# A change to a kernel

A Trainium2 kernel in raw Bass. Each change is traced through the code before it is run; then its result is given, and at the end why.

## The inputs

From the reference program:

~~~python
kernel_name = 'mk_seq_postln_d1_jaxref_r4_7d7797'
_drawn_inputs = setup_inputs
def setup_inputs(seed: int=0):
    np.random.seed(seed)
    _w = jnp.asarray
    def _L0_attn_setup():
        import jax, jax.numpy as jnp
        import numpy as np
        EMBED_DIM = 256
        NUM_HEADS = 16
        BLOCK_SIZE = 128
        GLOBAL_EVERY = 24
        def make_block_sparse_mask(seq_len):
            bi = jnp.arange(seq_len) // BLOCK_SIZE
            is_global = bi % GLOBAL_EVERY == 0
            allowed = (bi[:, None] == bi[None, :]) | is_global[:, None] | is_global[None, :]
            return jnp.where(allowed, 0.0, -jnp.inf).astype(jnp.float32)
        key = jax.random.key(seed)
        k_x, k_w, k_wo = jax.random.split(key, 3)
        B, L, D = (1, 1024, EMBED_DIM)
        x = jax.random.normal(k_x, (B, L, D), dtype=jnp.float32)
        w_qkv = jax.random.normal(k_w, (3 * D, D), dtype=jnp.float32) * 0.02
        b_qkv = jnp.zeros((3 * D,), dtype=jnp.float32)
        w_out = jax.random.normal(k_wo, (D, D), dtype=jnp.float32) * 0.02
        b_out = jnp.zeros((D,), dtype=jnp.float32)
        return {'x': x, 'w_qkv': w_qkv, 'b_qkv': b_qkv, 'w_out': w_out, 'b_out': b_out}
    _L0_attn_in = _L0_attn_setup()
    def _L0_ffn_setup():
        import jax, jax.numpy as jnp
        import numpy as np
        B, S, D = (4, 128, 256)
        E, K, H = (64, 8, 64)
        ES, HS = (2, 512)
        key = jax.random.key(seed)
        ks = jax.random.split(key, 8)
        scale = 0.02
        rn = lambda k, shape, s: jax.random.normal(k, shape, jnp.float32) * s
        return {'x': rn(ks[0], (B, S, D), 1.0), 'router_w': rn(ks[1], (D, E), scale), 'router_b': jnp.zeros((E,), jnp.float32), 'w1': rn(ks[2], (E, D, H), scale), 'b1': jnp.zeros((E, H), jnp.float32), 'w2': rn(ks[3], (E, H, D), scale), 'b2': jnp.zeros((E, D), jnp.float32), 'sw1': rn(ks[4], (ES, D, HS), scale), 'sb1': jnp.zeros((ES, HS), jnp.float32), 'sw2': rn(ks[5], (ES, HS, D), scale), 'sb2': jnp.zeros((ES, D), jnp.float32)}
    _L0_ffn_in = _L0_ffn_setup()
    _d = {'L0_attn_x': _L0_attn_in['x'], 'L0_attn_w_qkv': _L0_attn_in['w_qkv'], 'L0_attn_b_qkv': _L0_attn_in['b_qkv'], 'L0_attn_w_out': _L0_attn_in['w_out'], 'L0_attn_b_out': _L0_attn_in['b_out'], 'L0_ffn_router_w': _L0_ffn_in['router_w'], 'L0_ffn_router_b': _L0_ffn_in['router_b'], 'L0_ffn_w1': _L0_ffn_in['w1'], 'L0_ffn_b1': _L0_ffn_in['b1'], 'L0_ffn_w2': _L0_ffn_in['w2'], 'L0_ffn_b2': _L0_ffn_in['b2'], 'L0_ffn_sw1': _L0_ffn_in['sw1'], 'L0_ffn_sb1': _L0_ffn_in['sb1'], 'L0_ffn_sw2': _L0_ffn_in['sw2'], 'L0_ffn_sb2': _L0_ffn_in['sb2']}
    _x0 = _d['L0_attn_x']
    _d['L0_attn_x'] = jax.random.normal(jax.random.fold_in(jax.random.key(seed), 1), (4, 1024, 256), dtype=_x0.dtype)
    del _x0
    return _d
def setup_inputs(seed=0):
    import zlib
    import numpy as np
    out = dict(_drawn_inputs(seed))
    spreads = {'L0_attn_b_qkv': (0.0, 0.1),
     'L0_attn_b_out': (0.0, 0.1),
     'L0_ffn_router_b': (0.0, 0.401),
     'L0_ffn_b1': (0.0, 0.8),
     'L0_ffn_b2': (0.0, 0.1),
     'L0_ffn_sb1': (0.0, 0.1),
     'L0_ffn_sb2': (0.0, 0.1)}
    factors = {'L0_attn_w_qkv': 8.0, 'L0_ffn_w1': 6.144, 'L0_ffn_w2': 5.796}
    for name, (base, spread) in spreads.items():
        noise = np.random.default_rng([zlib.crc32(name.encode()), seed]).standard_normal(out[name].shape)
        drawn = base * np.exp(spread * noise) if base else spread * noise
        out[name] = jnp.asarray(drawn.astype(out[name].dtype))
    for name, factor in factors.items():
        out[name] = (out[name] * factor).astype(out[name].dtype)
    return out
~~~

## The kernel

This version passes the check below. Parts that the changes do not touch are left out, as marked.

~~~python
import concourse.bass as bass
from concourse import mybir
from contextlib import ExitStack
def post_ln_block_kernel(
    nc: bass.Bass,
    x: bass.AP,
    w_qkv: bass.AP,
    b_qkv: bass.AP,
    w_out: bass.AP,
    b_out: bass.AP,
    router_w: bass.AP,
    router_b: bass.AP,
    w1: bass.AP,
    b1: bass.AP,
    w2: bass.AP,
    b2: bass.AP,
    sw1: bass.AP,
    sb1: bass.AP,
    sw2: bass.AP,
    sb2: bass.AP,
    out: bass.AP,
):
# ... lines 23 to 26 left out
    B, L, D = x.shape
    NH, HD = 16, 16
    TB = 128
    NB = L // TB
    KD = D // 128
# ... lines 32 to 38 stand in the diff
    GT = 512
    NG = L // GT
    GB = GT // TB
    EPS = 1e-5
    SX, SW, SQ, SC = 2.0**6, 2.0**8, 2.0**5, 2.0**4
    SROW = 2.0**10
    UNITS = [None, None] + [list(range(i, min(i + 2, NB))) for i in range(1, NB, 2)]
    NU = len(UNITS)
    SLOT = [0, 1, 2, 0]
    NSLOT = 3
    BEFORE = [SLOT[:q].count(SLOT[q]) for q in range(NQ)]
    PERB = [SLOT.count(s) for s in range(NSLOT)]
# ... lines 51 to 57 stand in the diff
    xt = x.rearrange("b (t p) d -> b p t d", p=TB)
    ot = out.rearrange("b (t p) d -> b p t d", p=TB)
    ctx = ExitStack()
    with ctx:
        def sb(name, shape, dt=f32):
# ... lines 63 to 85 left out
        gate = kq[:, 3072:4096].rearrange("p (t e) -> p t e", t=NB)
# ... lines 87 to 89 left out
        work = sb("work", [128, 5120])
        pt = [work[:, 2048 * r:2048 * r + 2048].rearrange("p (g n) -> p g n", g=4) for r in range(2)]
        hs_ = [work[:, 512 * r:512 * r + 512] for r in range(2)]
        hc = [work[:, 1024 + 512 * r:1536 + 512 * r] for r in range(4)]
        hh = [work[:, 3072 + 256 * r:3328 + 256 * r].bitcast(f16) for r in range(4)]
        hl = [work[:, 4096 + 256 * r:4352 + 256 * r].bitcast(f16) for r in range(4)]
# ... lines 96 to 98 left out
        browraw = work[0:NC + 6, 2560:2688]
        sbraw = work[:, 2688:2944]
        w1h, w1l = sb("w1h", [128, KD, HID], f16), sb("w1l", [128, KD, HID], f16)
# ... lines 102 to 104 left out
        b2h, b2l = sb("b2h", [128, D], f16), sb("b2l", [128, D], f16)
# ... lines 106 to 108 left out
        sel = sb("sel", [128, NR, 128], f16)
        cwt = sb("cwt", [128, L], f16)
        ident = sb("ident", [128, 128])
# ... lines 112 to 114 left out
        mx = sb("mx", [128, 4, NB])
        mrh, mrl = sb("mrh", [32, TB], f16), sb("mrl", [32, TB], f16)
# ... lines 117 to 125 left out
        ps = ctx.enter_context(nc.psum_tensor("ps", [128, 8, 512], f32))
        OUT0 = 6
        s_first = sem("projection_weights_loaded")
# ... lines 129 to 151 left out
        s_row = [sem(f"max_rows_loaded{s}") for s in range(NSLOT)]
        s_ring, s_free = sem("ring_filled"), sem("ring_read")
        s_mx = sem("maxima_ready")
        s_mrh = sem("max_rows_high")
# ... lines 156 to 161 left out
        s_z, s_bs, s_ba = sem("ln1_sum_ready"), sem("ln1_stats"), sem("ln1_mean_var")
# ... lines 163 to 168 left out
        s_gt, s_cwh, s_cwl = sem("gates_transposed"), sem("gates_high"), sem("gates_low")
        s_u, s_cwb = sem("hidden_ready"), sem("gates_spread")
        s_silu, s_hc = sem("silu_done"), sem("hidden_gated")
        s_hh, s_hl = sem("hidden_high"), sem("hidden_low")
        s_dn = sem("down_done")
        s_ofree = sem("output_banks_free")
        s_z2, s_bs2, s_ba2 = sem("ln2_sum_ready"), sem("ln2_stats"), sem("ln2_mean_var")
# ... lines 176 to 178 left out
        s_top, s_gate = sem("top8_steps"), sem("gates_ready")
        NR_ROUTER = 6
        block = ctx.enter_context(nc.Block())
        def blocks(ap, i):
            return ap.rearrange("p (a c) -> p a c", c=TB)[:, 0:i + 1:i, :]
        def place(pos):
            return pos // 2, pos % 2
        def ring_after_rows(q):
            return (q + 1) * (MU + 1) + 2 * max(0, q - 1)
        def first_weights(eng, j):
            w = w_qkv[0:2 * D, :].rearrange("(j t c f) d -> j t f c d", j=2, t=4, c=2)
            for t in range(4):
                eng.dma_start(wraw[32 * t:32 * t + 32, 2 * j:2 * j + 2, :], w[j, t, :, :, :]).then_inc(s_first, 16)
            bias = b_qkv[0:2 * D].rearrange("(j t c f) -> j c t f", j=2, t=4, c=2)
            eng.dma_start(browraw[NC + 2 * j:NC + 2 * j + 2, :].rearrange("c (t f) -> c t f", t=4), bias[j])\
               .then_inc(s_first, 16)
        @block.sync
        def _(sp):
# ... lines 197 to 204 stand in the diff
            sp.dma_start(rraw, router_w.rearrange("(k p) e -> p k e", p=128)).then_inc(s_small, 16)
            for r in range(2):
                sp.dma_start(b2raw[E * r:E * r + E, :], b2).then_inc(s_small, 16)
            sp.wait_ge(s_init, 2 * NSLOT + 1)
            sp.wait_ge(s_slot2, 1)
            for slot in range(NSLOT):
                for e in range(2):
                    for j in range(2):
                        row = 96 + e + 2 * j
                        sp.dma_start(ks[slot][row:row + 1, 2 * e:2 * e + 2, :]
                                     .rearrange("p a (t c) -> p (a t) c", c=TB),
                                     srow[0:1, :].unsqueeze(1).to_broadcast([1, 2 * NB, TB]))\
                          .then_inc(s_rows, 16)
            def apart(signal, value):
                value = sp.to_reg(value)
                sp.wait_ge(s_init, 2 * NSLOT + 1)
                sp.wait_ge(signal, value)
            def stack_k(q):
                slot = SLOT[q]
                for e in range(2):
                    src = slice(32 * q + 16 * e, 32 * q + 16 * e + 16)
                    for r, part in enumerate((kh, kl, kh)):
                        rows = slice(32 * r + 16 * e, 32 * r + 16 * e + 16)
# ... lines 228 to 245 left out
            def rest(b):
                for q in range(NQ):
# ... lines 248 to 250 left out
                    for j, part in enumerate((mrh, mrl)):
                        sp.dma_start(qs[slot][96 + 2 * j:98 + 2 * j, :, :], part[:, :]).then_inc(s_row[slot], 16)
                    if q == 1:
                        sp.wait_ge(s_st, b * NQ * STEPS + STEPS)
                        stack_k(3)
                        stack_q(3)
            def store(b):
                for g in range(NG):
                    sp.wait_ge(s_n2, b * NB + (g + 1) * GB)
                    sp.dma_start(ot[b, :, g * GB:g * GB + GB, :] if isinstance(b, int) else
                                 ot[bass.ds(b, 1), :, g * GB:g * GB + GB, :].rearrange("o p t d -> (o p) t d"),
                                 y[:, g * GB:g * GB + GB, :]).then_inc(s_out, 16)
            front(0)
            with sp.Fori(0, B - 1) as b:
                rest(b)
                front(b + 1)
                store(b)
            rest(B - 1)
            store(B - 1)
            sp.wait_ge(s_rows, 4 * NSLOT * 16)
# ... lines 271 to 286 stand in the diff
            def load_x(dst, b, done):
                pool.dma_start(dst[:, :, :], xt[b] if isinstance(b, int) else
                               xt[bass.ds(b, 1)].rearrange("o p t d -> (o p) t d")).then_inc(done, 16)
            def load_piece(n):
                kind, i, j = PIECES[n]
                dst = raw[n % 2]
                if kind == "w1":
                    pool.dma_start(dst.rearrange("p (e h) -> p e h", h=HE),
                                   w1[j:j + 16, 128 * i:128 * i + 128, :].rearrange("e p h -> p e h"))\
                        .then_inc(s_raw[n % 2], 16)
                elif kind == "sw1":
                    pool.dma_start(dst.rearrange("p (e h) -> p e h", h=HS),
                                   sw1[:, 128 * i:128 * i + 128, :].rearrange("e p h -> p e h"))\
                        .then_inc(s_raw[n % 2], 16)
                else:
                    src = w2r if kind == "w2" else sw2r
# ... lines 303 to 307 left out
            pool.memset(ident[:, :], 0.0).then_inc(s_setup, 1)
            pool.memset(sel[:, :, :], 0.0).then_inc(s_setup, 1)
# ... lines 310 to 318 left out
            for n in range(len(PIECES)):
                high, low = split_target(*PIECES[n])
# ... lines 321 to 354 left out
        def _(act):
# ... lines 356 to 368 left out
            for k in range(3):
                cols = slice((0, NC, NC + 4)[k], (NC, NC + 4, NC + 6)[k])
# ... lines 371 to 376 left out
            def front(b):
                high_parts(tokh, s_xt, b * 4, s_xh, SX)
                for n in range(8):
# ... lines 380 to 383 left out
                    act.activation(proj[n % 2], ps[:, 4 + n % 4, :], ACT.Identity,
                                   bias=bcol[:, NC + j:NC + j + 1], scale=SQ / (SX * SW)).then_inc(s_q32, 1)
            def normalized(dst, first, last, done):
                for t in range(first, last):
                    act.activation(dst[:, t, :], dst[:, t, :], ACT.Identity, bias=nmr[:, t:t + 1],
                                   scale=rstd[:, t:t + 1]).then_inc(done, 1)
# ... lines 390 to 393 left out
                normalized(y, 0, NB, s_n2)
            def rest(b, more):
                for n in range(4):
                    act.wait_ge(s_prj, b * 12 + 8 + n + 1)
                    act.activation(vs[:, 2 * n:2 * n + 2, :, 0:HD].rearrange("p t h d -> p (t h) d"),
# ... lines 399 to 406 stand in the diff
                            w = 512 if UNITS[u] is None else 256 * len(UNITS[u])
                            act.wait_ge(s_st, b * NQ * STEPS + n + 1)
                            if unit >= 2:
                                act.wait_ge(s_pv, b * NQ * NU + unit - 1)
                            act.activation(pt[unit % 2][:, 2 * hp:2 * hp + 2, 0:w],
                                           ps[:, 2 + 2 * (n % 2):4 + 2 * (n % 2), 0:w], ACT.Exp,
                                           scale=HD**-0.5 / SQ**2).then_inc(s_exp, 1)
# ... lines 414 to 426 stand in the diff
                       .then_inc(s_ah, 1)
                for half in range(2):
                    act.wait_ge(s_var, b * 2 + half + 1)
                    act.activation(std[:, 4 * half:4 * half + 4], mv[:, 4 * half:4 * half + 4, 1], ACT.Sqrt)\
                       .then_inc(s_std, 1)
                    act.wait_ge(s_nm, b * 2 + half + 1)
                    normalized(y, 4 * half, 4 * half + 4, s_y)
# ... lines 434 to 458 stand in the diff
                        act.activation(hh[j % 4], hc[j % 4], ACT.Copy).then_inc(s_hh, 1)
                    else:
                        act.wait_ge(s_silu, fi * NC + c + 1)
# ... lines 462 to 475 stand in the diff
                            silu(g + 1, 0, 0)
                        high(g, c, c)
            front(0)
            with act.Fori(0, B - 1) as b:
                rest(b, True)
# ... lines 481 to 485 left out
        def _(dve):
# ... lines 487 to 495 left out
            def low_parts(dst, high, high_done, base, done, scale):
                for n in range(4):
                    k, half = n % 2, n // 2
                    cols = slice(512 * half, 512 * half + 512)
# ... lines 500 to 511 left out
            for k in range(KD):
                dve.scalar_tensor_tensor(repl[:, k, :], zero[:, :], bcol[:, NC + 4 + k:NC + 5 + k], reph[:, k, :],
                                         ALU.add, ALU.subtract).then_inc(s_rep, 1)
            dve.memset(ps[:, OUT0:OUT0 + 2, :], 0.0).then_inc(s_ofree, 1)
            dve.wait_ge(s_first, FIRST)
            dve.wait_ge(s_bvo, 1)
            dve.scalar_tensor_tensor(bo[:, :], ps[:, 5, 0:D], 1.0 / (SX * SW), bo[:, :], ALU.mult, ALU.add)\
               .then_inc(s_bo, 1)
            def front(b):
                low_parts(tokl, tokh, s_xh, b * 4, s_xl, SX)
                for n in range(8):
                    c, half = (n // 2) % 2, n % 2
                    high, low = (kh, kl) if n < 4 else (qh, ql)
                    cols = slice(512 * half, 512 * half + 512)
                    dve.wait_ge(s_q32, b * 8 + n + 1)
                    dve.tensor_copy(high[:, c, cols], proj[n % 2]).then_inc(s_qkh, 1)
# ... lines 528 to 534 stand in the diff
                for t in range(first, last):
                    apart(stats, b * NB + t + 1)
                    dve.bn_aggr(mv[:, t, :], bst[:, t, :]).then_inc(aggregated, 1)
            def norm_variance(first, last, aggregated, count, var):
                dve.wait_ge(aggregated, count)
                dve.tensor_scalar(mv[:, first:last, 1], mv[:, first:last, 1], EPS, None, ALU.add).then_inc(var, 1)
            def norm_scale(first, last, b, std_ready, recip, shift):
                dve.wait_ge(std_ready, b + 1)
                dve.reciprocal(rstd[:, first:last], std[:, first:last]).then_inc(recip, 1)
                dve.wait_ge(recip, b + 1)
                dve.scalar_tensor_tensor(nmr[:, first:last], mv[:, first:last, 0], -1.0, rstd[:, first:last],
                                         ALU.mult, ALU.mult).then_inc(shift, 1)
            def second_stats(b, g):
                def ready(t):
                    if t % GB < GB - 1:
# ... lines 550 to 556 stand in the diff
                norm_scale(0, NB, b, s_std2, s_rstd2, s_nm2)
            front(0)
            dve.wait_ge(s_small, SMALL)
            init(dve.memset(vs[:, :, :, :].rearrange("p t h d -> p (t h) d")[:, :, HD:HD + 1], 1.0))
            init(dve.tensor_tensor(sb2s[:, :], sb2s[:, :], sbraw, ALU.add))
            init(dve.tensor_scalar(rwh[:, :, :], rraw, SW, None, ALU.mult))
            init(dve.tensor_scalar(b2h[:, :], b2raw, SW, None, ALU.mult))
            dve.wait_ge(s_init, steps[0])
            init(dve.scalar_tensor_tensor(rwl[:, :, :], rraw, SW, rwh[:, :, :], ALU.mult, ALU.subtract))
            init(dve.scalar_tensor_tensor(b2l[:, :], b2raw, SW, b2h[:, :], ALU.mult, ALU.subtract))
            assert steps[0] == SETUP_DVE
            def rest(b):
                ring = 0
                def normalize(q, half):
                    o = ps[:, ring % 2, :].rearrange("p (t g d) -> p t g d", t=4, g=4)
                    n = 2 * q + half
                    dve.wait_ge(s_ring, b * RING + ring + 1)
                    dve.reciprocal(rc[:, half, :, :], o[:, :, :, HD]).then_inc(s_rc, 1)
                    dve.wait_ge(s_rc, b * 2 * NQ + n + 1)
                    dve.tensor_tensor(
                        att[:, 4 * half:4 * half + 4, 64 * q:64 * q + 64].rearrange("p t (g d) -> p t g d", g=4),
                        o[:, :, :, 0:HD], rc[:, half, :, :].unsqueeze(3).to_broadcast([128, 4, 4, HD]),
                        ALU.mult).then_inc(s_free, 1)
                for it in range(NQ + 1):
                    for s in range(STEPS):
                        if it < NQ:
                            for m in (2 * s, 2 * s + 1):
                                pos, u = m // NU, m % NU
                                dve.wait_ge(s_ring, b * RING + ring + 1)
                                if UNITS[u] is None:
                                    dst, src = mxp[:, pos, u:u + 1], ps[:, ring % 2, :]
                                else:
                                    k = len(UNITS[u])
                                    dst = mx[:, pos, UNITS[u][0]:UNITS[u][0] + k]
# ... lines 591 to 597 left out
                        if s == 3 and it == NQ:
                            for half in range(2):
                                cols = slice(512 * half, 512 * half + 512)
# ... lines 601 to 604 left out
                                dve.scalar_tensor_tensor(atl[:, 0, cols], ps[:, ring % 2, :], SX, ath[:, 0, cols],
                                                         ALU.mult, ALU.subtract).then_inc(s_free, 1)
                                ring += 1
                    if it < NQ:
                        dve.wait_ge(s_free, b * RING + ring)
                        dve.tensor_reduce(mx[:, :, 0:1].rearrange("p g o -> p (g o)"), mxp[:, :, :],
                                          axis=AX.X, op=ALU.max).then_inc(s_mx, 1)
                        dve.wait_ge(s_mrh, b * NQ + it + 1)
                        dve.scalar_tensor_tensor(mrl[:, :], ps[0:32, ring % 2, 0:TB], -1.0 / SROW, mrh[:, :],
                                                 ALU.mult, ALU.subtract).then_inc(s_free, 1)
                        ring += 1
                        assert ring == ring_after_rows(it)
                for half in range(2):
                    normalize(NQ - 1, half)
                    ring += 1
                assert ring == RING
                for half in range(2):
                    cols = slice(512 * half, 512 * half + 512)
                    dve.wait_ge(s_ah, b * 2 + half + 1)
                    dve.scalar_tensor_tensor(atl[:, 1, cols], ps[:, 2 + half, :], SX, ath[:, 1, cols],
                                             ALU.mult, ALU.subtract).then_inc(s_al, 1)
                dve.wait_ge(s_xb, b + 1)
                for half in range(2):
                    for t in range(4 * half, 4 * half + 4):
                        dve.wait_ge(s_op, b * 4 + t // 2 + 1)
# ... lines 630 to 641 stand in the diff
                                         ALU.mult, ALU.add).then_inc(s_rt, 1)
                dve.wait_ge(s_rt, b * NR_ROUTER + 1)
                dve.reduce_max(rmax[:, :], lg[:, :, :], axis=AX.X).then_inc(s_rt, 1)
                dve.wait_ge(s_rt, b * NR_ROUTER + 2)
                dve.tensor_tensor(lg[:, :, :], lg[:, :, :], rmax[:, :].unsqueeze(2).to_broadcast([128, NB, E]),
                                  ALU.subtract).then_inc(s_rt, 1)
# ... lines 648 to 699 stand in the diff
                    for t in range(GB):
                        z = dve.scalar_tensor_tensor(
                            y[:, g * GB + t, :], ps[:, OUT0 + t // 2, 256 * (t % 2):256 * (t % 2) + 256],
                            1.0 / (SC * SW), y[:, g * GB + t, :], ALU.mult, ALU.add)
                        z.then_inc(s_z2 if t < GB - 1 else s_ofree, 1)
            with dve.Fori(0, B - 1) as b:
# ... lines 706 to 711 left out
        def _(pe):
            def transposed(src, done):
                for n in range(4):
                    k, half = n % 2, n // 2
                    for t in range(4):
                        last = pe.transpose(ps[:, n, 128 * t:128 * t + 128],
                                            src[:, 4 * half + t, 128 * k:128 * k + 128], ident[:, :])
                    last.then_inc(done, 1)
            def parts(dst, stationary, moving, start=True, stop=True, skip=False):
# ... lines 721 to 723 left out
                for n, (s, m) in enumerate(terms):
                    last = pe.matmul(dst, s, m, start=start and n == 0, stop=stop and n == len(terms) - 1,
                                     skip_group_check=skip)
# ... lines 727 to 735 left out
            def projections(b):
                pe.wait_ge(s_xl, b * 4 + 4)
                for n in range(8):
# ... lines 739 to 742 left out
                    cols = slice(512 * half, 512 * half + 512)
# ... lines 744 to 746 left out
            def rest(b, more):
                def value_block(t):
                    if t == 0:
                        pe.wait_ge(s_q32, b * 8 + 8)
                    toks = slice(TB * t, TB * t + TB)
                    last = parts(ps[:, 4 + t // 2, 256 * (t % 2):256 * (t % 2) + 256],
                                 [[m[:, k, toks] for k in range(KD)] for m in (tokh, tokl)],
                                 [[w[:, k, 512:768] for k in range(KD)] for w in (wth, wtl)])
                    if t % 2:
                        last.then_inc(s_prj, 1)
                ring = 0
                def maxima_unit(q, m):
                    pos, u = m // NU, m % NU
                    pr = place(pos)[1]
                    slot = SLOT[q]
                    if ring >= 2:
                        pe.wait_ge(s_free, b * RING + ring - 1)
                    bank = ring % 2
                    if UNITS[u] is None:
                        last = pe.matmul(ps[:, bank, :], qs[slot][:, pr, 0:TB],
                                         ks[slot][:, pos, 512 * u:512 * u + 512], start=True, stop=True)
                    else:
                        for n, i in enumerate(UNITS[u]):
                            last = pe.matmul(ps[:, bank, 256 * n:256 * n + 256],
# ... lines 771 to 776 stand in the diff
                    slot = SLOT[q]
                    if n >= 2:
                        pe.wait_ge(s_exp, b * NQ * STEPS + n - 1)
                    for a in range(2):
# ... lines 781 to 783 left out
                        if UNITS[u] is None:
                            last = pe.matmul(ps[:, bank, :], ks[slot][:, pos, 0:TB],
                                             qs[slot][:, pr, 512 * u:512 * u + 512], start=True, stop=True)
                        else:
                            for m, i in enumerate(UNITS[u]):
                                last = pe.matmul(ps[:, bank, 256 * m:256 * m + 256],
                                                 ks[slot][:, pos, TB * i:TB * i + TB],
                                                 blocks(qs[slot][:, pr, :], i), start=True, stop=True)
                    last.then_inc(s_st, 1)
                def sum_values(q, u):
                    unit = q * NU + u
                    pe.wait_ge(s_exp, b * NQ * STEPS + q * STEPS + 2 * u + 2)
                    if u == 0 and q >= 1:
                        pe.wait_ge(s_oacc, b * NQ + q)
                    end = u == NU - 1
# ... lines 799 to 807 left out
                    for i, bank, dst, src, start, stop in products:
                        for g in range(4):
                            pos = 2 * (g % 2) + g // 2
                            last = pe.matmul(ps[32 * g:32 * g + HD + 1, bank, dst], vs[:, i, 4 * q + g, :],
                                             pt[unit % 2][:, pos, src], start=start, stop=stop,
                                             skip_group_check=True)
                    last.then_inc(s_pv, 1)
                def output_back(q):
                    nonlocal ring
                    pe.wait_ge(s_oacc, b * NQ + q + 1)
                    for half in range(2):
                        pe.wait_ge(s_free, b * RING + ring - 1)
                        for t in range(4):
                            cols = slice(TB * (4 * half + t), TB * (4 * half + t) + TB)
                            last = pe.transpose(ps[:, ring % 2, TB * t:TB * t + TB], oacc[:, cols], ident[:, :])
                        last.then_inc(s_ring, 1)
                        ring += 1
                for it in range(NQ + 1):
                    for s in range(STEPS + LEAD):
                        if it < NQ and s < STEPS:
                            if s == 0:
                                pe.wait_ge(s_stk[SLOT[it]],
                                           (b * PERB[SLOT[it]] + BEFORE[it] + 1) * 16 * STACK_DMAS)
                            maxima_unit(it, 2 * s)
                            ring += 1
                            maxima_unit(it, 2 * s + 1)
# ... lines 834 to 839 stand in the diff
                            for half in range(2):
                                pe.wait_ge(s_free, b * RING + ring - 1)
                                for t in range(4):
                                    last = pe.transpose(ps[:, ring % 2, TB * t:TB * t + TB],
                                                        att[:, 4 * half + t, 0:128], ident[:, :])
                                last.then_inc(s_ring, 1)
                                ring += 1
                        if it >= 1 and s >= LEAD:
                            q, r = it - 1, s - LEAD
                            if r == 0:
                                if q == 0:
                                    pe.wait_ge(s_v, b * 4 + 4)
                                pe.wait_ge(s_row[SLOT[q]],
                                           (b * PERB[SLOT[q]] + BEFORE[q] + 1) * 16 * ROW_DMAS)
# ... lines 854 to 867 stand in the diff
                for half in range(2):
                    for t in range(4):
                        last = pe.transpose(ps[:, 2 + half, TB * t:TB * t + TB], att[:, 4 * half + t, 128:256],
                                            ident[:, :])
                    last.then_inc(s_at, 1)
                for t in range(NB):
                    pe.wait_ge(s_al, b * 2 + t // 4 + 1)
                    toks = slice(TB * t, TB * t + TB)
                    last = parts(ps[:, 4 + t // 2, 256 * (t % 2):256 * (t % 2) + 256],
                                 [[m[:, k, toks] for k in range(KD)] for m in (ath, atl)],
                                 [[w[:, k, 768:1024] for k in range(KD)] for w in (wth, wtl)])
                    if t % 2:
                        last.then_inc(s_op, 1)
                for n in range(4):
                    k, half = n % 2, n // 2
                    for t in range(4 * half, 4 * half + 4):
                        pe.wait_ge(s_y, b * NB + t + 1)
                        last = pe.transpose(ps[:, n, 128 * (t % 4):128 * (t % 4) + 128],
                                            y[:, t, 128 * k:128 * k + 128], ident[:, :])
                    last.then_inc(s_yt, 1)
                pe.wait_ge(s_init, SETUP_DVE)
                for t in range(NB):
                    toks = slice(TB * t, TB * t + TB)
                    pe.wait_ge(s_yl, b * 4 + 2 * (t // 4) + 2)
                    last = parts(ps[:, 4, E * t:E * t + E],
                                 [[m[:, k, toks] for k in range(KD)] for m in (tokh, tokl)],
                                 [[w[:, k, :] for k in range(KD)] for w in (rwh, rwl)])
                last.then_inc(s_lg, 1)
                def up(g, c, j):
                    cols = slice(128 * c, 128 * c + 128) if isinstance(c, int) else bass.ds(c * 128, 128)
                    toks = slice(GT * g, GT * g + GT)
                    if not isinstance(c, int) or c >= 2 or g > 0:
                        pe.wait_ge(s_silu, (b * NG + g) * NC + c - 1)
# ... lines 901 to 920 stand in the diff
                        if isinstance(c, int):
                            ws = [w[:, c, :] for w in (w2h, w2l)]
                        else:
# ... lines 924 to 965 stand in the diff
            pe.wait_ge(s_rep, 2 * KD)
            parts(ps[:, 5, 0:D], [[m[:, k, :] for k in range(KD)] for m in (reph, repl)],
                  [[w[:, k, 768:1024] for k in range(KD)] for w in (wth, wtl)]).then_inc(s_bvo, 1)
            pe.wait_ge(s_bo, 1)
            projections(0)
            with pe.Fori(0, B - 1) as b:
# ... lines 972 to 995 left out
~~~

## The check

Each version is built for the chip and then run in the instruction-level simulator with its race detector on. The run must end, and the outputs must be finite and agree with the reference within bounds. A version can fail by a data race, a semaphore race, a deadlock, NaN or inf, wrong values, a read of memory that it has not written, or a refusal by the build. The simulator fills memory that was never written with NaN and refuses most reads of bytes that still belong to an earlier tile.

## Change 1, to the kernel above

~~~diff
--- before.py
+++ after.py
@@ -32,7 +32,8 @@
     E, _, HE = w1.shape
     ES, _, HS = sw1.shape
     NR = E * HE // 128
-    NC = NR + ES * HS // 128
+    NS = ES * HS // 128
+    NC = NS + NR
     HID = NC * 128
     TOPK = 8
     NQ = 4
@@ -51,7 +52,9 @@
     STACK_DMAS, ROW_DMAS = 10, 2
     MU = 4 * NU
     STEPS = 2 * NU
+    GATES_AT = 4
     LEAD = 2
+    ROWS_AT = STEPS + 1
     RING = NQ * (MU + 1 + 2) + 2
     FIRST, SMALL = 16 * 16, 6 * 16
     SETUP_DVE = 7 + 2 * NSLOT
@@ -197,8 +200,8 @@
             first_weights(sp, 0)
             sp.dma_start(wraw[:, 4:6, :], w_qkv[2 * D:3 * D, :].rearrange("(c p) d -> p c d", p=128))\
               .then_inc(s_first, 16)
-            sp.dma_start(browraw[0:NR, :], b1.rearrange("(c a) h -> c (a h)", a=128 // HE)).then_inc(s_first, 16)
-            sp.dma_start(browraw[NR:NC, :], sb1.rearrange("e (c h) -> (e c) h", h=128)).then_inc(s_first, 16)
+            sp.dma_start(browraw[NS:NC, :], b1.rearrange("(c a) h -> c (a h)", a=128 // HE)).then_inc(s_first, 16)
+            sp.dma_start(browraw[0:NS, :], sb1.rearrange("e (c h) -> (e c) h", h=128)).then_inc(s_first, 16)
             sp.dma_start(sb2s[:, :], sb2[0, :].partition_broadcast(128)).then_inc(s_small, 16)
             sp.dma_start(sbraw, sb2[1, :].partition_broadcast(128)).then_inc(s_small, 16)
             sp.dma_start(rb[:, :], router_b.partition_broadcast(128)).then_inc(s_small, 16)
@@ -271,16 +274,16 @@
             sp.wait_ge(s_out, B * NG * 16)
         PIECES = [("w1", k, e0) for k in range(KD) for e0 in range(0, E, 16)]
         PIECES += [("sw1", k, 0) for k in range(KD)]
-        PIECES += [("w2", c, 0) for c in range(0, NR, 4)] + [("sw2", c, 0) for c in range(0, NC - NR, 4)]
+        PIECES += [("w2", c, 0) for c in range(0, NR, 4)] + [("sw2", c, 0) for c in range(0, NS, 4)]
         w2r = w2.rearrange("(c a) h d -> (a h) c d", a=128 // HE)
         sw2r = sw2.rearrange("e (c p) d -> p (e c) d", p=128)
         def split_target(kind, i, j):
             if kind == "w1":
-                cols = slice(j * HE, j * HE + 1024)
+                cols = slice(NS * 128 + j * HE, NS * 128 + j * HE + 1024)
                 return w1h[:, i, cols], w1l[:, i, cols]
             if kind == "sw1":
-                return w1h[:, i, NR * 128:HID], w1l[:, i, NR * 128:HID]
-            c = i if kind == "w2" else NR + i
+                return w1h[:, i, 0:NS * 128], w1l[:, i, 0:NS * 128]
+            c = NS + i if kind == "w2" else i
             return (w[:, c:c + 4, :].rearrange("p c d -> p (c d)") for w in (w2h, w2l))
         @block.gpsimd
         def _(pool):
@@ -399,8 +402,19 @@
                                    ps[:, 4 + n, :].rearrange("p (a d) -> p a d", d=HD), ACT.Copy,
                                    scale=1.0 / (SX * SW)).then_inc(s_v, 1)
                 for it in range(NQ + 1):
+                    def rows():
+                        act.wait_ge(s_ring, b * RING + ring_after_rows(it))
+                        if it >= 1:
+                            p = it - 1
+                            act.wait_ge(s_row[SLOT[p]], (b * PERB[SLOT[p]] + BEFORE[p] + 1) * 16 * ROW_DMAS)
+                        act.activation(mrh[:, :], ps[0:32, (ring_after_rows(it) - 1) % 2, 0:TB], ACT.Copy,
+                                       scale=-1.0 / SROW).then_inc(s_mrh, 1)
+                    if it == 0:
+                        rows()
                     if it >= 1:
                         for s in range(STEPS):
+                            if it < NQ and s == ROWS_AT - LEAD:
+                                rows()
                             n = (it - 1) * STEPS + s
                             u, hp = s // 2, s % 2
                             unit = (it - 1) * NU + u
@@ -414,13 +428,6 @@
                         act.wait_ge(s_pv, b * NQ * NU + it * NU)
                         act.activation(oacc.rearrange("p (a n) -> p a n", a=2), ps[:, OUT0:OUT0 + 2, :],
                                        ACT.Copy).then_inc(s_oacc, 1)
-                    if it < NQ:
-                        act.wait_ge(s_ring, b * RING + ring_after_rows(it))
-                        if it >= 1:
-                            p = it - 1
-                            act.wait_ge(s_row[SLOT[p]], (b * PERB[SLOT[p]] + BEFORE[p] + 1) * 16 * ROW_DMAS)
-                        act.activation(mrh[:, :], ps[0:32, (ring_after_rows(it) - 1) % 2, 0:TB], ACT.Copy,
-                                       scale=-1.0 / SROW).then_inc(s_mrh, 1)
                 for half in range(2):
                     act.wait_ge(s_at, b * 2 + half + 1)
                     act.activation(ath[:, 1, 512 * half:512 * half + 512], ps[:, 2 + half, :], ACT.Copy, scale=SX)\
@@ -434,25 +441,28 @@
                 high_parts(tokh, s_yt, b * 4, s_yh, SX)
                 act.wait_ge(s_rt, b * NR_ROUTER + 3)
                 act.activation(lg[:, :, :], lg[:, :, :], ACT.Exp).then_inc(s_e, 1)
-                for n in range(2):
-                    act.wait_ge(s_gt, b * 2 + n + 1)
-                    act.activation(cwt[:, 512 * n:512 * n + 512], ps[:, 4 + n, :], ACT.Copy, scale=SC)\
-                       .then_inc(s_cwh, 1)
+                def gate_parts():
+                    for n in range(2):
+                        act.wait_ge(s_gt, b * 2 + n + 1)
+                        act.activation(cwt[:, 512 * n:512 * n + 512], ps[:, 4 + n, :], ACT.Copy, scale=SC)\
+                           .then_inc(s_cwh, 1)
                 def silu(g, c, j):
                     fi = b * NG + g
                     act.wait_ge(s_u, fi * NC + c + 1)
-                    if not isinstance(c, int) or 2 <= c < NR + 2:
+                    if isinstance(c, int) and 2 <= c < NS + 2:
+                        act.wait_ge(s_hl, fi * NC + c - 1)
+                    elif not isinstance(c, int) or c >= NS + 2:
+                        act.wait_ge(s_hc, fi * NR + c - NS - 1)
+                    elif g > 0:
                         act.wait_ge(s_hc, fi * NR + c - 1)
-                    elif g > 0 or c >= 2:
-                        act.wait_ge(s_hl, fi * NC + c - 1)
                     bias = bcol[:, c:c + 1] if isinstance(c, int) else bcol[:, bass.ds(c, 1)]
                     act.activation(hs_[j % 2], ps[:, j % 2, :], ACT.Silu, bias=bias,
                                    scale=1.0 / (SX * SW)).then_inc(s_silu, 1)
                 def high(g, c, j):
                     fi = b * NG + g
-                    routed = not isinstance(c, int) or c < NR
+                    routed = not isinstance(c, int) or c >= NS
                     if routed:
-                        act.wait_ge(s_hc, fi * NR + c + 1)
+                        act.wait_ge(s_hc, fi * NR + c - NS + 1)
                     if not isinstance(c, int) or c >= 4 or g > 0:
                         act.wait_ge(s_dn, fi * NC + c - 3)
                     if routed:
@@ -462,14 +472,16 @@
                         act.activation(hh[j % 4], hs_[j % 2], ACT.Copy, scale=SC).then_inc(s_hh, 1)
                 silu(0, 0, 0)
                 for g in range(NG):
-                    for c in range(4):
+                    for c in range(NS):
+                        if g == 0 and c == GATES_AT:
+                            gate_parts()
                         silu(g, c + 1, c + 1)
                         high(g, c, c)
-                    with act.Fori(1, NR // 4 - 1) as it:
+                    with act.Fori(NS // 4, NC // 4 - 1) as it:
                         for j in range(4):
                             silu(g, it * 4 + j + 1, j + 1)
                             high(g, it * 4 + j, j)
-                    for c in range(NR - 4, NC):
+                    for c in range(NC - 4, NC):
                         if c + 1 < NC:
                             silu(g, c + 1, c + 1)
                         elif g + 1 < NG:
@@ -528,7 +540,7 @@
                     dve.wait_ge(s_qkh, b * 8 + n + 1)
                     dve.tensor_tensor(low[:, c, cols], proj[n % 2], high[:, c, cols], ALU.subtract)\
                        .then_inc(s_qkl, 1)
-            def norm_stats(first, last, b, ready, per_block, stats, aggregated):
+            def norm_stats(first, last, b, ready, stats, aggregated):
                 for t in range(first, last):
                     ready(t)
                     dve.bn_stats(bst[:, t, :], y[:, t, :]).then_inc(stats, 1)
@@ -550,7 +562,7 @@
                         apart(s_z2, (b * NG + g) * (GB - 1) + t % GB + 1)
                     else:
                         apart(s_ofree, b * NG + g + 2)
-                norm_stats(g * GB, g * GB + GB, b, ready, 1, s_bs2, s_ba2)
+                norm_stats(g * GB, g * GB + GB, b, ready, s_bs2, s_ba2)
             def second_norm(b):
                 second_stats(b, NG - 1)
                 norm_variance(0, NB, s_ba2, b * NB + NB, s_var2)
@@ -630,12 +642,24 @@
                         dve.scalar_tensor_tensor(y[:, t, :], ps[:, 4 + t // 2, 256 * (t % 2):256 * (t % 2) + 256],
                                                  1.0 / (SX * SW), y[:, t, :], ALU.mult, ALU.add)\
                            .then_inc(s_z, 1)
-                    norm_stats(4 * half, 4 * half + 4, b, lambda t: dve.wait_ge(s_z, b * NB + t + 1), 1,
+                    norm_stats(4 * half, 4 * half + 4, b, lambda t: dve.wait_ge(s_z, b * NB + t + 1),
                                s_bs, s_ba)
                     norm_variance(4 * half, 4 * half + 4, s_ba, b * NB + 4 * half + 4, s_var)
                 for half in range(2):
                     norm_scale(4 * half, 4 * half + 4, b * 2 + half, s_std, s_rstd, s_nm)
                 low_parts(tokl, tokh, s_yh, b * 4, s_yl, SX)
+                def gated(g, c, j):
+                    fi = b * NG + g
+                    dve.wait_ge(s_silu, fi * NC + c + 1)
+                    dve.wait_ge(s_cwb, fi * NR + c - NS + 1)
+                    dve.tensor_tensor(hc[j % 4], hs_[j % 2], ps[:, 2 + j % 2, :], ALU.mult).then_inc(s_hc, 1)
+                def low(g, c, j):
+                    dve.wait_ge(s_hh, (b * NG + g) * NC + c + 1)
+                    if not isinstance(c, int) or c >= NS:
+                        dve.tensor_tensor(hl[j % 4], hc[j % 4], hh[j % 4], ALU.subtract).then_inc(s_hl, 1)
+                    else:
+                        dve.scalar_tensor_tensor(hl[j % 4], hs_[j % 2], SC, hh[j % 4],
+                                                 ALU.mult, ALU.subtract).then_inc(s_hl, 1)
                 dve.wait_ge(s_lg, b + 1)
                 dve.scalar_tensor_tensor(lg[:, :, :], ps[:, 4, :].rearrange("p (t e) -> p t e", e=E),
                                          1.0 / (SX * SW), rb[:, :].unsqueeze(1).to_broadcast([128, NB, E]),
@@ -648,52 +672,46 @@
                 apart(s_e, b + 1)
                 for t in range(NB):
                     dve.max(top[:, t, :], lg[:, t, :]).then_inc(s_top, 1)
+                low(0, 0, 0)
                 apart(s_top, b * 2 * NB + NB)
                 for t in range(NB):
                     dve.match_replace(untop[:, t, :], top[:, t, :], lg[:, t, :], -1.0).then_inc(s_top, 1)
                 dve.tensor_reduce(nsum[:, :], top[:, :, :], axis=AX.X, op=ALU.add, negate=True)\
                    .then_inc(s_rt, 1)
+                low(0, 1, 1)
                 dve.wait_ge(s_top, b * 2 * NB + 2 * NB)
                 dve.wait_ge(s_rt, b * NR_ROUTER + 4)
                 dve.reciprocal(nsum[:, :], nsum[:, :]).then_inc(s_rt, 1)
                 dve.scalar_tensor_tensor(untop[:, :, :], untop[:, :, :], 0.0, lg[:, :, :],
                                          ALU.max, ALU.subtract).then_inc(s_rt, 1)
+                low(0, 2, 2)
                 dve.wait_ge(s_rt, b * NR_ROUTER + 6)
                 for n in range(2):
                     dve.tensor_tensor(gate[:, :, E * n:E * n + E], untop[:, :, :],
                                       nsum[:, :].unsqueeze(2).to_broadcast([128, NB, E]), ALU.mult)\
                        .then_inc(s_gate, 1)
+                low(0, 3, 3)
                 for n in range(2):
                     cols = slice(512 * n, 512 * n + 512)
                     dve.wait_ge(s_cwh, b * 2 + n + 1)
                     dve.scalar_tensor_tensor(cwt[E:2 * E, cols], ps[E:2 * E, 4 + n, :], SC, cwt[E:2 * E, cols],
                                              ALU.mult, ALU.subtract).then_inc(s_cwl, 1)
-                def gated(g, c, j):
-                    fi = b * NG + g
-                    dve.wait_ge(s_silu, fi * NC + c + 1)
-                    dve.wait_ge(s_cwb, fi * NR + c + 1)
-                    dve.tensor_tensor(hc[j % 4], hs_[j % 2], ps[:, 2 + j % 2, :], ALU.mult).then_inc(s_hc, 1)
-                def low(g, c, j):
-                    dve.wait_ge(s_hh, (b * NG + g) * NC + c + 1)
-                    if not isinstance(c, int) or c < NR:
-                        dve.tensor_tensor(hl[j % 4], hc[j % 4], hh[j % 4], ALU.subtract).then_inc(s_hl, 1)
-                    else:
-                        dve.scalar_tensor_tensor(hl[j % 4], hs_[j % 2], SC, hh[j % 4],
-                                                 ALU.mult, ALU.subtract).then_inc(s_hl, 1)
-                gated(0, 0, 0)
                 for g in range(NG):
-                    with dve.Fori(0, NR // 4 - 1) as it:
+                    for c in range(NS):
+                        if c == NS - 1:
+                            gated(g, NS, NS)
+                        if g > 0 or c >= GATES_AT:
+                            low(g, c, c)
+                        if g > 0 and c == NS // 2:
+                            second_stats(b, g - 1)
+                    with dve.Fori(NS // 4, NC // 4 - 1) as it:
                         for j in range(4):
                             gated(g, it * 4 + j + 1, j + 1)
                             low(g, it * 4 + j, j)
-                    for c in range(NR - 4, NC):
-                        if c + 1 < NR:
+                    for c in range(NC - 4, NC):
+                        if c + 1 < NC:
                             gated(g, c + 1, c + 1)
-                        elif c == NC - 1 and g + 1 < NG:
-                            gated(g + 1, 0, 0)
                         low(g, c, c)
-                        if g > 0 and c == NR + 2:
-                            second_stats(b, g - 1)
                     if g == 0:
                         dve.wait_ge(s_yb, b + 1)
                     dve.wait_ge(s_dn, (b * NG + g + 1) * NC)
@@ -771,6 +789,11 @@
                                              qs[slot][:, pr, TB * i:TB * i + TB],
                                              blocks(ks[slot][:, pos, :], i), start=True, stop=True)
                     last.then_inc(s_ring, 1)
+                def rows(q):
+                    pe.wait_ge(s_mx, b * NQ + q + 1)
+                    pe.wait_ge(s_free, b * RING + ring - 1)
+                    pe.transpose(ps[0:32, ring % 2, 0:TB], mx[:, :, :].rearrange("p g t -> p (g t)"),
+                                 ident[:, :]).then_inc(s_ring, 1)
                 def scores(q, s):
                     n = q * STEPS + s
                     u, hp = s // 2, s % 2
@@ -834,6 +857,9 @@
                             ring += 1
                         if it == 0 and s < NB:
                             value_block(s)
+                        if 0 < it < NQ and s == ROWS_AT:
+                            rows(it)
+                            ring += 1
                         if s == 1 and it >= 2:
                             output_back(it - 2)
                         if s == 3 and it == NQ:
@@ -854,14 +880,11 @@
                             scores(q, r)
                             if r % 2 and r >= 3:
                                 sum_values(q, (r - 3) // 2)
+                    if it == 0:
+                        rows(it)
+                        ring += 1
                     if it >= 1:
                         sum_values(it - 1, NU - 1)
-                    if it < NQ:
-                        pe.wait_ge(s_mx, b * NQ + it + 1)
-                        pe.wait_ge(s_free, b * RING + ring - 1)
-                        pe.transpose(ps[0:32, ring % 2, 0:TB], mx[:, :, :].rearrange("p g t -> p (g t)"),
-                                     ident[:, :]).then_inc(s_ring, 1)
-                        ring += 1
                 output_back(NQ - 1)
                 assert ring == RING
                 pe.wait_ge(s_free, b * RING + RING)
@@ -901,20 +924,22 @@
                     parts(ps[:, j % 2, :], [[w[:, k, cols] for k in range(KD)] for w in (w1h, w1l)],
                           [[m[:, k, toks] for k in range(KD)] for m in (tokh, tokl)]).then_inc(s_u, 1)
                 def spread(g, c, j):
-                    if not isinstance(c, int) or c >= 2 or g > 0:
-                        pe.wait_ge(s_hc, (b * NG + g) * NR + c - 1)
-                    one = sel[:, c, :] if isinstance(c, int) else \
-                        sel[:, bass.ds(c, 1), :].rearrange("p o m -> p (o m)")
+                    if not isinstance(c, int) or c >= NS + 2 or g > 0:
+                        pe.wait_ge(s_hc, (b * NG + g) * NR + c - NS - 1)
+                    one = sel[:, c - NS, :] if isinstance(c, int) else \
+                        sel[:, bass.ds(c - NS, 1), :].rearrange("p o m -> p (o m)")
                     pe.matmul(ps[:, 2 + j % 2, :], one, cwt[:, GT * g:GT * g + GT],
                               start=True, stop=True).then_inc(s_cwb, 1)
-                def opening(g):
-                    pe.wait_ge(s_ofree, b * NG + g + 1)
+                def gated_bias(g):
                     for t in range(GB):
                         toks = cwt[:, GT * g + TB * t:GT * g + TB * t + TB]
                         dst = ps[:, OUT0 + t // 2, 256 * (t % 2):256 * (t % 2) + 256]
-                        pe.matmul(dst, toks, b2h[:, :], start=t % 2 == 0, stop=False, skip_group_check=True)
-                        pe.matmul(dst, toks, b2l[:, :], start=False, stop=False, skip_group_check=True)
+                        for part in (b2h, b2l):
+                            pe.matmul(dst, toks, part[:, :], start=False, stop=False, skip_group_check=True)
                 def down(g, c, j, end=False):
+                    first = isinstance(c, int) and c == 0
+                    if first:
+                        pe.wait_ge(s_ofree, b * NG + g + 1)
                     pe.wait_ge(s_hl, (b * NG + g) * NC + c + 1)
                     for t in range(GB):
                         toks = slice(TB * t, TB * t + TB)
@@ -924,42 +949,42 @@
                             ws = [w[:, bass.ds(c, 1), :].rearrange("p o d -> p (o d)") for w in (w2h, w2l)]
                         last = parts(ps[:, OUT0 + t // 2, 256 * (t % 2):256 * (t % 2) + 256],
                                      [[h[j % 4][:, toks]] for h in (hh, hl)], [[w] for w in ws],
-                                     start=False, stop=end, skip=True)
+                                     start=first and t % 2 == 0, stop=end, skip=True)
                     last.then_inc(s_dn, 1)
                 pe.wait_ge(s_wstep, 3 * len(PIECES))
                 pe.wait_ge(s_setup, 4)
                 up(0, 0, 0)
                 up(0, 1, 1)
-                pe.wait_ge(s_gate, b * 2 + 2)
-                for n in range(2):
-                    for t in range(4):
-                        last = pe.transpose(ps[:, 4 + n, TB * t:TB * t + TB], gate[:, 4 * n + t, :], ident[:, :])
-                    last.then_inc(s_gt, 1)
-                pe.wait_ge(s_cwl, b * 2 + 2)
-                spread(0, 0, 0)
-                spread(0, 1, 1)
                 for g in range(NG):
-                    for c in range(4):
+                    for c in range(NS):
+                        if g == 0 and c == GATES_AT:
+                            pe.wait_ge(s_gate, b * 2 + 2)
+                            for n in range(2):
+                                for t in range(4):
+                                    last = pe.transpose(ps[:, 4 + n, TB * t:TB * t + TB], gate[:, 4 * n + t, :],
+                                                        ident[:, :])
+                                last.then_inc(s_gt, 1)
                         up(g, c + 2, c)
-                        spread(g, c + 2, c)
-                        if c == 0:
-                            opening(g)
+                        if c + 2 >= NS:
+                            if g == 0 and c + 2 == NS:
+                                pe.wait_ge(s_cwl, b * 2 + 2)
+                            spread(g, c + 2, c)
                         down(g, c, c)
-                    with pe.Fori(1, NR // 4 - 1) as it:
+                    gated_bias(g)
+                    with pe.Fori(NS // 4, NC // 4 - 1) as it:
                         for j in range(4):
                             up(g, it * 4 + j + 2, j)
                             spread(g, it * 4 + j + 2, j)
                             down(g, it * 4 + j, j)
-                    for c in range(NR - 4, NC):
+                    for c in range(NC - 4, NC):
                         if c + 2 < NC:
                             up(g, c + 2, c)
-                            if c + 2 < NR:
-                                spread(g, c + 2, c)
+                            spread(g, c + 2, c)
                         elif g + 1 < NG:
                             up(g + 1, c + 2 - NC, c)
-                            spread(g + 1, c + 2 - NC, c)
                         elif c == NC - 1 and more:
                             pe.wait_ge(s_silu, (b * NG + NG) * NC)
+                            pe.wait_ge(s_hc, (b * NG + NG) * NR)
                             front(b + 1)
                         down(g, c, c, c == NC - 1)
             front(0)
~~~

### Trace

1. The diff in order:
   - Chunk order: `NS` = 8, `NR` = 32, `NC` = 40. Shared chunks become 0..7 and routed chunks 8..39 (`browraw`, `split_target`, `PIECES`).
   - Constants `GATES_AT` = 4 and `ROWS_AT` = 13.
   - ACT: the `mrh` copy moves into `rows()`, `gate_parts()` moves inside the chunk loop, and the waits of `silu` and `high` are rewritten.
   - DVE: `norm_stats` loses a parameter, `gated` and `low` move up, `low(0, 0..3)` is interleaved with the router, and `second_stats` moves to c = 4.
   - PE: `rows(q)` on a ring bank, `spread` at index c-NS, `gated_bias`, `down` with `start=first`, new loop bounds, and a `s_hc` wait before `front(b + 1)`.

2. Layout. `browraw[NS:NC]` takes 32 rows of b1 and `browraw[0:NS]` takes 8 rows of sb1, 40 as before. w1 columns start at 1024 + 64j; with j = 48 the end is 1024 + 3072 + 1024 = 5120 = HID. sw1 takes 0:1024. w2 goes to chunks 8 + i, the last being 36..39; sw2 goes to 0..3 and 4..7. All three agree on the new order, and no bytes are added.

3. Does the earlier row transpose keep the ring count? For it = 0 there are 24 maxima and one row, 25. For it = 1, PE adds 24, then `rows` at s = 13 gives 50; `ring_after_rows(1)` = 2·25 = 50. For it = 2, `output_back(0)` at s = 1 adds 2: 50 + 2 + 24 + 1 = 77 = 3·25 + 2. The counts match. The loop has 14 trips, so s = 13 is reached.

4. Can the rows deadlock? PE at s = 13 issues `rows` before `scores(q, 11)`, and the maxima that its `s_mx` needs are from s ≤ 11. ACT calls `rows()` at exp s = 11, after exps 0..10, whose scores came at s ≤ 12. DVE waits `s_mrh` after its maxima and returns for the next. For it ≥ 1, `mrh` is overwritten only after the `s_row` wait for p = it-1. DVE writes `mx` again only after `s_mrh`, which follows the transpose. No cycle is seen.

5. Can the interleaved DVE router block? `low(0, 0, 0)` waits `s_hh` 1: ACT `silu(0)`, `silu(1)`, `high(0)`, fed by `up(0)` and `up(1)`, which PE now issues before the gates. `silu(2)` needs `s_hl` 1, `silu(3)` needs 2, and `silu(4)` needs 3. `low(0, 3, 3)` needs `s_hh` 4, after `silu(4)`; low(2) already gave 3. PE reaches c = 4 after `down(3)` (`s_hl` 4), and `s_gate` came before low(3). ACT `gate_parts` gets `s_gt` and DVE gets `s_cwh`. PE waits `s_cwl` at c = 6. This runs through.

6. Reuse of `hh` and `hl`: `high(4)` waits `s_dn` ≥ 1, so `down(0)` has read slot 0; `low(4)` follows through `s_hh`. `hc[0]` is written by `gated(8)` and next by `gated(12)`, which on DVE comes after `low(11)` waited `s_hh` 12, so ACT's read in `high(8)` is over.

7. Accumulation. `down(0)` waits `s_ofree`, and at t = 0 and t = 2 starts with `start=True`, one per bank of OUT0 and OUT0+1; t = 1 and t = 3 use other columns and overwrite where the bits are clear. By the Trainium skill's PSUM page `first_mm` clears the bank's bits on the quadrants written, so for these groups, open together on all 128 partitions, one per bank, issued first, is a sound form. `gated_bias` comes after `down(7)`, with `s_cwl` already waited at c = 6, and adds.

8. Now `hs_` reuse, two slots of `work`. `silu(c)` writes `hs_[c % 2]`. The last DVE reader of chunk c-2 is `low(c-2)` when it is shared (`dve.scalar_tensor_tensor(hl[j % 4], hs_[j % 2], SC, ...)`) and `gated(c-2)` when it is routed.
   - c = 2: static, `s_hl` ≥ 1, low(0). Right.
   - c = 8: static call from c = 7, `s_hl` ≥ 7, low(6). Right.
   - c = 10: `s_hc` ≥ 1, gated(8). Right.
   - g = 1: c = 0 gives 31 and c = 1 gives 32, gated(38) and gated(39). Right.

9. What does c = 9 wait for? The static loop `for c in range(NS)` ends with `silu(g, 8, 8)`, `high(g, 7, 7)`. Then `act.Fori(NS // 4, NC // 4 - 1)` begins with it = 2, j = 0: `silu(g, it * 4 + j + 1, j + 1)`, chunk 9. There c is not an int, so `if isinstance(c, int) and 2 <= c < NS + 2` is false, and `elif not isinstance(c, int) or c >= NS + 2` gives `s_hc` ≥ fi·32 + 9 - 8 - 1 = fi·32 + 0. That value was reached by the previous group. The branch written for c = 9 is never used by it.

10. Does anything else order low(7) before `silu(9)`? low(7) reads `hs_[1]`, and j + 1 = 1 also gives `hs_[1]`. low(7) starts after `s_hh` ≥ fi·40 + 8, which is `high(7)`, the ACT instruction immediately before.
    - `silu(9)` also waits `s_u` ≥ fi·40 + 10, that is `up(9)`. PE issues it at c = 7 before `down(7)`; the latest `s_hl` wait before it is `down(6)`, value 7, low(6). `up(9)` itself waits `s_silu` ≥ 8.
    - ACT's earlier waits reach `s_hl` 7 in `silu(8)` and `s_dn` 4 in `high(7)`.
    - DVE's order is `gated(g, 8, 8)` and then `low(7)`, so even `s_hc` 1 would not show low(7) done.

    Nothing orders them: DVE reads `hs_[1]` while ACT may write it, in both groups of every batch. The Trainium skill's overview says engines run in parallel and are ordered only by semaphores; an engine's own `Fori` adds no wait on DVE.

11. Remaining places. Dynamic c from 10 on takes the right `s_hc` count. `Fori(2, 9)` covers 8..35 and the tail 36..39. `spread(10)` waits `s_hc` ≥ fi·32 + 1, gated(8), same bank 2. `up` keeps its `s_silu` waits. The wait on `s_hc` (b·2+2)·32 before `front(b + 1)` covers banks 2 and 3. `second_stats` for g = 0 sits after `s_ofree` increments issued earlier on DVE.

12. Weighing: no deadlock or index fault was found before the FFN. An unordered pair is low(7) reading and `silu(9)` writing `hs_[1]`, present on every schedule and visible to a race detector whatever the timing. Values may be right or wrong; the race should be reported first. The forecast is a data race.

Verdict before the run: it fails with a data race (chance of passing: 5 in 100).

### Result

The version failed with a data race.

~~~text
RaceCondition: Single-core race (core 0)
WRITE(work) without proper synchronization with prior op READ(work) which is DVE instruction #236, but this WRITE is only synchronized with DVE instructions through #234.
Prior Instruction I-2807 : DVE TensorScalarPtr wait:S[hidden_high]>=R[DVE_tmp_2804] out=[dt.float16@work_set+9728:[[10240, 128], [1, 512]]] in=[dt.float32@work_set+512:[[5120, 128], [1, 512]], 16, dt.float16@work_set+7680:[[10240, 128], [1, 512]]] op0=AluOpType.mult reverse0=False op1=AluOpType.subtract reverse1=False apply_transpose=False is_tensor_scalar_addr=False is_scalar_tensor_tensor=True is_tensor_tensor_scan=False negate_second_output=False  update:S[hidden_low]++1
Current Instruction I-1070 : ACT Activation out=[dt.float32@work_set+512:[[5120, 128], [1, 512]]] in=[dt.float32@ps_set+512:[[4096, 128], [1, 512]], dt.float32@bcol_set:R[Activation_tmp_1068][[46, 128], [1, 1]], 0.00006103515625, 0] func=ActivationFunctionType.Silu  update:S[silu_done]++1
~~~

## Trying a fix

Steps 9 and 10 of the trace found it: DVE #236, I-2807, is low(7) reading `hs_[1]` at `work` offset 512, and I-1070 is `silu(9)` writing it, synchronized only through #234. A repair can make ACT count low(7), `s_hl` ≥ fi·40 + 8, before the `Fori`.

~~~diff
--- before.py
+++ after.py
@@ -478,4 +478,5 @@
                         silu(g, c + 1, c + 1)
                         high(g, c, c)
+                    act.wait_ge(s_hl, (b * NG + g) * NC + NS)
                     with act.Fori(NS // 4, NC // 4 - 1) as it:
                         for j in range(4):
~~~

The wait counts low(7), so chunk 9 cannot overwrite `hs_[1]` early in either group. It cannot block: `high(7)` and `silu(8)` stand before it on ACT, and `spread(8)` at c = 6 feeds `gated(8)`, which precedes low(7) on DVE. Later chunks keep their `s_hc` counts. The remaining risk is a second fault that this race hid, perhaps aliasing in left-out lines at a group or batch boundary; a pass is likelier. Chance of passing: 84 in 100.

The patched version passed the check.

The pass confirms that the added wait orders `low(7)` before `silu(9)`, and that no second fault shows in the simulator; the patched version was not run on a chip. The patch cures the fault. It stands right before the write that needs it, so it gives up no overlap and no part of the change. The count need not stand in a wait of its own before the `Fori`: if the first trip were unrolled in Python, the static call of `silu` for chunk 9 would take its `s_hl` branch and wait for the same value. The other hunks were not tested one by one.

## Why change 1 failed

The rule is in the message and the Trainium skill's overview page: engines run in parallel, ordered only by semaphores. In the old kernel routed chunks came first, so a register-valued `c` in `silu` always followed routed chunks. Within a batch, the chunks two places after a shared one were static, with an `s_hl` wait. A chip could overwrite `hs_[1]` before `low(7)` has read it (not run).

The trace in hindsight. The forecast before the first run was right. Steps 9 and 10 decided it, and they hold.

Step 6 is false where it says `gated(12)` "comes after `low(11)` waited `s_hh` 12". In the DVE loop at `j` = 3, `gated` precedes `low`, so `gated(12)` follows `low(10)`, which waited `s_hh` 11. Its conclusion holds, since `high(8)` gives `s_hh` 9.

The result settles the race. The patched version, with every hunk of the change kept, also bears out in the simulator the closings on the ring count, the deadlock questions and the accumulation order.

To carry over. When chunks are reordered and a wait is chosen by `isinstance(c, int)`, evaluate that choice for the first trips of the dynamic loop, where a chunk two earlier may still be of the other kind and have a different last reader.
